# A change to a kernel

A Trainium2 kernel in raw Bass. Each change is traced through the code before it is run; then its result is given, and at the end why.

## The inputs

The reference program's inputs, by name, type and shape:

~~~text
L0_attn_x: float32 [4, 2048, 256]
L0_attn_w_qkv: float32 [768, 256]
L0_attn_w_out: float32 [256, 256]
L0_ffn_w_router: float32 [8, 256]
L0_ffn_w_gate: float32 [512, 256]
L0_ffn_w_down: float32 [8, 256, 512]
L0_c: float32 [4, 256]
L0_wmod: float32 [256, 1536]
~~~

## The kernel

This version passes the check below. Parts that the changes do not touch are left out, as marked.

~~~python
from contextlib import ExitStack
import concourse.bass as bass
from concourse import mybir
F32 = mybir.dt.float32
BF16 = mybir.dt.bfloat16
F32R = mybir.dt.float32r
I32 = mybir.dt.int32
ALU = mybir.AluOpType
ACT = mybir.ActivationFunctionType
AX_X = mybir.AxisListType.X
P = 128
D = 256
DC = D // P
H = 16
DH = D // H
HC = H // DC
VW = 32
SW = DH + 1
# ... lines 19 to 25 left out
GW = GT * P
E = 8
# ... lines 28 to 38 left out
def adaln_block(nc, x, wqkv, wo, wr, wg, wd, c, wmod, out, xe, mod_rows):
    with ExitStack() as ctx:
        def sb(name, shape, dt=F32):
            return ctx.enter_context(nc.sbuf_tensor(name, shape, dt))
        def ps(name):
            return ctx.enter_context(nc.psum_tensor(name, [P, 512], F32))
        def sem(name):
            return ctx.enter_context(nc.semaphore(name))
        X = sb("X", [P, TILES, D])
        QT = sb("QT", [P, 2, DC, GW])
        QM = sb("QM", [P, 2, 2, DC, P])
        KT = sb("KT", [P, 2, DC, GW])
        VA = sb("VA", [P, 2, GT, H, SW])
        hT = sb("hT", [P, 2, DC, GW], F32R)
        N1 = sb("N1", [P, GT, D])
        N2 = sb("N2", [P, GT, D])
        Hrow = sb("Hrow", [P, 2, GT, ROW])
# ... lines 56 to 62 stand in the diff
        og = sb("og", [P, D])
        w_qkv = sb("w_qkv", [P, 2, DC, 3 * D], F32R)
        w_o = sb("w_o", [P, DC, D])
        w_r = sb("w_r", [P, DC, 32])
        lgT = sb("lgT", [P, P])
        w_g = sb("w_g", [P, 2, DC, F], F32R)
        cT = sb("cT", [P, DC, BATCH])
        cS = sb("cS", [P, DC, BATCH])
        saca = sb("saca", [P, 2 * DC, BATCH])
        MB = sb("MB", [P, BATCH, 3, D])
        ident = sb("ident", [P, P])
# ... lines 74 to 80 stand in the diff
        base = sb("base", [P, E])
        eid = sb("eid", [P, E])
        tokf = sb("tokf", [P, GT])
        carry = sb("carry", [P, 4, 2])
        mhalf = sb("mhalf", [P, GT])
        idle = sb("idle", [P, 6])
        erow = sb("erow", [P, 1, D + 4])
        st1 = sb("st1", [P, GT, 6])
        mv1 = sb("mv1", [P, GT, 2])
# ... lines 90 to 99 left out
        den = sb("den", [P, H])
        rden = sb("rden", [P, H])
# ... lines 102 to 123 left out
        with ExitStack() as attention:
            Sm = attention.enter_context(nc.sbuf_tensor("Sm", [P, 2, H, P], F32))
# ... lines 126 to 129 left out
        Smf = Sm[:].rearrange("p a h i -> p (a h i)")
        tmp, sgn = (KT[0:BATCH, 1, i, :].rearrange("p (k d) -> p k d", k=2) for i in range(2))
        wmod_sb = Smf[:, 0:DC * 6 * D].rearrange("p (a n) -> p a n", a=DC)
        KTf = KT[:].rearrange("p a c n -> p (a c n)")
        QTf = QT[:].rearrange("p a c n -> p (a c n)")
# ... lines 135 to 140 left out
        VAf = VA[:].rearrange("p a t h w -> p (a t h w)")
# ... lines 142 to 146 left out
        WD_raw = [N1[:], h2T[:].rearrange("p c n -> p (c n)").rearrange("p (f n) -> p f n", f=FC)]
        WD = [[wq_flat[:, k * 1024:(k + 1) * 1024].rearrange("p (f n) -> p f n", f=FC) for k in range(2)],
              [wq_flat[:, 2048:3072].rearrange("p (f n) -> p f n", f=FC), w_d_lo[:]]]
        Xr = [Hrow[:, i // 2, (i % 2) * 2:(i % 2) * 2 + 2, :] for i in range(4)]
        Xr.append(QTf[:, 0:2 * ROW].rearrange("p (a r) -> p a r", a=2))
        XT = [a.rearrange("p (k c n) -> p k c n", k=2, c=DC)
              for a in (KS[:].rearrange("p k c n -> p (k c n)"), VS[:].rearrange("p k c n -> p (k c n)"))]
        Ys = [EXf[:, i * 512:(i + 1) * 512].rearrange("p (a n) -> p a n", a=2) for i in range(2)]
        bs = [VAf[:, 2048 + i * 16:2064 + i * 16] for i in range(2)]
# ... lines 156 to 163 stand in the diff
        x_in = [sem("x_in0"), sem("x_in1")]
        w_in = sem("w_in")
        wq_in = sem("wq_in")
        wm_in = [sem("wm_in_sa_ca"), sem("wm_in_rest")]
        c_in = sem("c_in")
        init_out = sem("init_out")
        fills = sem("fills")
        consts = sem("consts")
        wipe = sem("wipe")
# ... lines 173 to 179 left out
        dve_setup = sem("dve_setup")
# ... lines 181 to 196 left out
        sm_done = sem("sm_done")
        knt_full = sem("knt_full")
        kn_done = sem("kn_done")
        state_full = sem("state_full")
        sbd_done = sem("sbd_done")
        av_done = sem("av_done")
        ot_done = sem("ot_done")
# ... lines 204 to 208 left out
        at_done = sem("at_done")
        op_full = sem("op_full")
        og_done = sem("og_done")
# ... lines 212 to 239 left out
        wd_hi = sem("wd_hi")
        wd_lo = sem("wd_lo")
        gate_full = sem("gate_full")
        silu_done = sem("silu_done")
        hid_hi = sem("hid_hi")
        hid_lo = sem("hid_lo")
        y_full = sem("y_full")
        meta = sem("meta")
# ... lines 248 to 254 stand in the diff
                eng.wait_ge(s, n)
        def run_slots(eng, slot, early=None):
            for it in (-1, 0, 1):
                for j in range(8):
                    slot(it, j, it * 8 + j)
                    if early and it <= 0:
                        early(8 * it + 8 + j)
            with eng.Fori(2, TILES // 8 - 1) as it:
# ... lines 263 to 269 left out
        def tile_ok(n):
            return 0 <= n < TILES
        def group_ok(n):
            return 0 <= n < GROUPS
        def halves(it, back):
            return (it - back) // 2 if isinstance(it, int) else (it - back) // 2
# ... lines 276 to 278 left out
        def _(sp):
# ... lines 280 to 293 left out
            sp.dma_start(MB[:].rearrange("p b k d -> p b (k d)"),
                         mod_rows[:, 0:3 * D].unsqueeze(0).to_broadcast([P, BATCH, 3 * D])).then_inc(mb_in, 16)
# ... lines 296 to 301 left out
            def leave(i, k):
# ... lines 303 to 306 left out
                at_least(sp, sent[k], i * 128)
                sp.dma_start(Hrow[:, k, :, D + 4:ROW],
                             mod_rows[bass.ds(i // 2, 1), 3 * D:4 * D].unsqueeze(1).to_broadcast([P, GT, D])
# ... lines 310 to 339 left out
                        load_wd(ep, s // BS, n)
                    load_rows(ep, s, 10 * n + s)
            expert_pair(0, 0)
            with sp.Fori(1, E // 2) as ep:
                expert_pair(ep, 1)
        @block.gpsimd
        def _(pool):
            pool.memset(w_r[:], 0.0).then_inc(wr_zero, 1)
# ... lines 348 to 354 stand in the diff
            pool.memset(Sbd[:], 0.0).then_inc(consts, 1)
            pool.memset(mhalf[:], -0.5).then_inc(consts, 1)
            pool.memset(macc[:], 0.0).then_inc(consts, 1)
            pool.memset(e12[:], 1.0).then_inc(consts, 1)
            pool.iota(rev[:], [[-1, E]], base=E, channel_multiplier=0,
                      allow_small_or_imprecise_dtypes=True).then_inc(consts, 1)
            pool.iota(base[:], [[CAP, E]], base=0, channel_multiplier=0,
                      allow_small_or_imprecise_dtypes=True).then_inc(consts, 1)
            pool.iota(eid[:], [[1, E]], base=0, channel_multiplier=0,
                      allow_small_or_imprecise_dtypes=True).then_inc(consts, 1)
            pool.iota(tokf[:], [[P, GT]], base=0, channel_multiplier=1,
# ... lines 366 to 372 stand in the diff
            pool.affine_select(out=tri[:], in_=tri[:], pattern=[[0, 2], [1, P]], compare_op=ALU.is_ge, fill=0.0,
# ... lines 374 to 387 stand in the diff
                pool.tensor_tensor(idle[:, k:k + 1], mhalf[:, 0:1], mhalf[:, 0:1], ALU.add).then_inc(breath, 1)
            def slot_(it, j, n):
                T = it * 8 + j
                G = it * 2 + j // 4
                gn, q, gp, tp = n // 4, j % 4, (j // 4) % 2, j % 2
                leaving = q < 2 and group_ok(gn - 3)
                if leaving and q == 0:
                    at_least(pool, rested, G - 3)
# ... lines 396 to 402 left out
                def modulate():
# ... lines 404 to 406 left out
                    b = halves(it, 0 if gp == 1 else 1)
# ... lines 408 to 421 left out
                if q == 3 and group_ok(gn - 1) and gn != GROUPS:
# ... lines 423 to 430 left out
                if q == 0 and group_ok(gn + 1) and gn >= 0:
# ... lines 432 to 440 left out
                if q == 2 and group_ok(gn - 1) and gn != GROUPS:
                    deviations(rs2, vp2, nm2, nb2, vpe2, pow2, rstd2, G)
                if q == 2 and group_ok(gn + 2):
                    deviations(rs1, vp1, nm1, nb1, vpe1, pow1, rstd1, G + 3)
                if tile_ok(n - 1):
                    pool.wait_ge(og_done, T)
# ... lines 447 to 450 left out
                if q == 2 and group_ok(gn - 1) and gn != GROUPS:
# ... lines 452 to 457 left out
            pool.wait_ge(consts, N_CONST)
# ... lines 459 to 488 left out
        def _(act):
# ... lines 490 to 495 left out
            act.activation(w_qkv[:, 0], w_qkv_raw, ACT.Copy).then_inc(w_hi, 1)
            def early(j):
                if j == 3:
                    act.wait_ge(mod_mm, 1)
                    act.activation(saca[:, 0:DC, :], MA[:, 0:DC * BATCH].rearrange("p (a b) -> p a b", a=DC),
                                   ACT.Copy).then_inc(mod_ev, 1)
                    act.activation(saca[:, DC:2 * DC, :],
                                   MA[:, DC * BATCH:2 * DC * BATCH].rearrange("p (a b) -> p a b", a=DC),
                                   ACT.Copy, bias=1.0).then_inc(mod_ev, 1)
                    act.wait_ge(mod_ev, 2)
                if j == 9:
                    act.wait_ge(w_in, 48)
                    act.activation(w_g[:, 0], w_g_raw, ACT.Copy).then_inc(w_hi, 1)
                if j == 11:
                    act.wait_ge(consts, N_CONST)
                    act.dma_start(xe[:, 0:D + 4].rearrange("(p n) r -> p n r", p=P),
                                  erow[:].to_broadcast([P, SLOTS // P, D + 4])).then_inc(init_out, 16)
            def stage1_transposed(it, G, cidx, bcol):
                N = G + 1
                act.wait_ge(pj_full, 8 * N + 2)
                act.activation(hT_raw[:, cidx, :], PJ[cidx][:], ACT.Identity,
                               scale=saca[:, DC + cidx, bass.ds(bcol, 1)],
                               bias=saca[:, cidx, bass.ds(bcol, 1)]).then_inc(h_raw, 1)
            def stage1_hi(G, cidx):
                N = G + 1
                act.wait_ge(h_raw, 2 * N + cidx + 1)
                act.activation(hT[:, 0, cidx, :], hT_raw[:, cidx, :], ACT.Copy).then_inc(h_hi, 1)
            def stage1_qk(G, m, npar, n_next):
                N = G + 1
                act.wait_ge(pj_full, 8 * N + m + 3)
                if n_next >= 1 or m >= 2:
                    act.wait_ge(phi_done, 4 * N + m - 1)
                if n_next >= 2:
                    act.wait_ge(av_done, 4 * (N - 1))
                dst = QT if m < 2 else KT
                act.activation(EX[:, m % 2, :], PJ[m % 2][:], ACT.Exp)
                act.activation(dst[:, npar, m % 2, :], PJ[m % 2][:], ACT.Relu).then_inc(pj_read, 1)
# ... lines 533 to 535 left out
            def ln2_norm(it, G, gn, gp):
# ... lines 537 to 539 left out
                elif gn >= 2:
# ... lines 541 to 550 left out
            def take(dst, src, s_full, G):
                act.wait_ge(s_full, G - 1)
                act.activation(dst[:], src, ACT.Copy).then_inc(taken, 1)
            def next_tile_queries(T, q, gp, tp, n):
# ... lines 555 to 559 left out
                for odd in range(2):
                    act.activation(QM[:, 1 - tp, odd], QT[:, g1, :, q1 * P:(q1 + 1) * P], ACT.Copy,
                                   scale=parity[:, odd:odd + 1]).then_inc(q_masked, 1)
            def stage1_v(G, u, npar, n_next):
                N = G + 1
                act.wait_ge(pj_full, 8 * N + u + 7)
                if n_next >= 2:
                    act.wait_ge(av_done, 4 * (N - 1))
                act.activation(VA[:, npar, 2 * u:2 * u + 2, :, 0:DH],
                               PJ[u][:].rearrange("p (t h e) -> p t h e", t=2, h=H),
                               ACT.Copy).then_inc(pj_read, 1)
            def slot_(it, j, n):
# ... lines 572 to 574 left out
                npar, nx = 1 - gp, n // 4 + 1
                tp = j % 2
                stage1 = group_ok(nx)
                if q == 1 and group_ok(gn - 2):
                    act.wait_ge(lgt_full, G - 1)
                    act.activation(lgT[:], PJ[1][:, 0:P], ACT.Copy).then_inc(lgt_done, 1)
                if tile_ok(n + 1) and q != 3:
                    next_tile_queries(T, q, gp, tp, n)
                if q == 1 and group_ok(gn - 2):
                    take(lg, lg_ps[:, :, 0:E], lg_full, G)
                if q == 3 and group_ok(gn - 2):
                    take(pos, pos_ps, pos_full, G)
                if q == 0 and group_ok(gn - 2):
                    for cidx in range(DC):
                        act.wait_ge(h2t_full, 2 * (G - 2) + cidx + 1)
                        if gn >= 3:
                            act.wait_ge(lg_full, G - 2)
                        act.activation(h2T[:, cidx, :], PJ[cidx][:], ACT.Copy).then_inc(h2t_done, 1)
# ... lines 593 to 616 stand in the diff
                    act.activation(ATs[:].rearrange("p c i -> p (c i)"), MA[:, 0:D], ACT.Copy).then_inc(at_done, 1)
                if stage1 and q == 0:
                    stage1_hi(G, 1)
                if tile_ok(n + 1) and q == 3:
                    next_tile_queries(T, q, gp, tp, n)
                if tile_ok(n):
# ... lines 623 to 629 stand in the diff
                    ln1_norm(G, gn + 2)
                if stage1:
                    if q == 1:
                        stage1_qk(G, 1, npar, nx)
                    elif q == 2:
                        stage1_qk(G, 3, npar, nx)
                    elif q == 3:
                        stage1_v(G, 1, npar, nx)
                if q == 2 and group_ok(gn - 2):
# ... lines 639 to 642 left out
            act.wait_ge(dve_setup, 2)
            run_slots(act, slot_, early)
            def hidden(ep, s, n):
                S = ep * (2 * BS) + s
                for hh in range(2):
# ... lines 648 to 651 left out
                    f = slice(2 * hh, 2 * hh + 2)
                    act.activation(hid_raw[s % 2][:, f, :], SC[hh].rearrange("p (f n) -> p f n", f=2),
                                   ACT.Silu).then_inc(silu_done, 1)
                    act.wait_ge(silu_done, 2 * S + hh + 1)
                    act.activation(hid[s % 2][0][:, f, :], hid_raw[s % 2][:, f, :], ACT.Copy).then_inc(hid_hi, 1)
            def slots_hi(ep, s, n):
# ... lines 658 to 661 left out
                act.activation(XT[s % 2][:, 0].rearrange("p c n -> p (c n)"), PJ[s % 2][:],
                               ACT.Copy).then_inc(xt_hi, 1)
            def down_hi(ep, k, n):
# ... lines 665 to 667 left out
                act.activation(WD[k][0], WD_raw[k], ACT.Copy).then_inc(wd_hi, 1)
# ... lines 669 to 678 left out
                slots_hi(0, s, s)
            hidden(0, 0, 0)
            for s in range(2 * BS):
                step_b(0, s, s, False)
            with act.Fori(1, E // 2 - 1) as ep:
                for s in range(2 * BS):
                    step_b(ep, s, 10, False)
            for s in range(2 * BS):
                step_b(E // 2 - 1, s, 10, True)
        @block.vector
        def _(dve):
            dve.memset(VA[:], 1.0).then_inc(dve_setup, 1)
            def early(j):
                if j == 0:
                    dve.wait_ge(consts, N_CONST)
# ... lines 694 to 699 stand in the diff
                if j == 4:
                    for cidx in range(DC):
                        dve.wait_ge(h_hi, cidx + 1)
                        dve.tensor_tensor(hT[:, 1, cidx, :], hT_raw[:, cidx, :], hT[:, 0, cidx, :].bitcast(F32),
                                          ALU.subtract).then_inc(h_lo, 1)
                if j == 7:
                    dve.wait_ge(mod_mm, 3)
                    dve.tensor_copy(mod12[:, 0:2, :], OBm).then_inc(gate_fix, 1)
                    dve.tensor_scalar(mod12[:, 2, :], SBm[:, 0, :], 1.0, None, ALU.add)
# ... lines 709 to 712 left out
                    dve.tensor_scalar(sgn, gate, 0.0, 2.0, ALU.is_ge, ALU.mult).then_inc(gate_fix, 1)
# ... lines 714 to 720 left out
            OBm, SBm = (a[0:BATCH, :].rearrange("p (k d) -> p k d", k=2) for a in SC)
            def masked_scores(T, pair, tp, n):
                dve.wait_ge(sc_full[pair], 2 * T + 2)
                if pair == 0 and n >= 2:
                    dve.wait_ge(av_done, T - 1)
                o = Sm[:, tp].rearrange("p (c f) i -> p c (f i)", c=DC)[:, :, 4 * pair * P:(4 * pair + 4) * P]
                dve.tensor_tensor(o.rearrange("p c (k w) -> p c k w", k=2),
                                  SCW[:, 2 * pair:2 * pair + 2, :].rearrange("p k (c w) -> p c k w", c=DC),
# ... lines 729 to 735 stand in the diff
                dve.wait_ge(den_done, T)
                dve.reciprocal(rden[:], den[:]).then_inc(rden_done, 1)
                between()
                dve.wait_ge(rden_done, T)
                at_least(dve, at_full, T - 1)
                dve.tensor_tensor(An[:], on[:, :, 0:DH], rden[:].unsqueeze(2).to_broadcast([P, H, DH]),
                                  ALU.mult).then_inc(an_done, 1)
# ... lines 743 to 749 stand in the diff
                dst = (QT if m < 2 else KT)[:, npar, m % 2, :]
                dve.wait_ge(pj_read, 6 * N + m + 1)
                dve.scalar_tensor_tensor(dst, dst, 1.0, EX[:, m % 2, :], ALU.add, ALU.min).then_inc(phi_done, 1)
            def ln_tail(st, mv, vp, nm, s_ag, s_vp, count):
                for t in range(GT):
                    dve.bn_aggr(mv[:, t, :], st[:, t, :]).then_inc(s_ag, 1)
                dve.wait_ge(s_ag, 4 * count)
                dve.tensor_scalar(nm[:].unsqueeze(2), mv[:, :, 0:1], -1.0, None, ALU.mult)
                dve.tensor_scalar(vp[:].unsqueeze(2), mv[:, :, 1:2], LN_EPS, None, ALU.add).then_inc(s_vp, 1)
            def ln1_stats(it, G, gp):
                L = G + 2
                xi = it + 2 if not isinstance(it, int) else it + 2
# ... lines 762 to 765 left out
            revb = rev[:].unsqueeze(1).to_broadcast([P, GT, E])
            def wide(a):
                return a.unsqueeze(2).to_broadcast([P, GT, E])
            def done(ins):
                ins.then_inc(route, 1)
            def choose(g, k):
# ... lines 772 to 777 left out
                elif k == 1:
                    done(dve.tensor_tensor(lp[:], lg[:], wide(lmax[:]), ALU.subtract))
                elif k == 2:
                    done(dve.tensor_scalar(lp[:], lp[:], -104.0, None, ALU.max))
                elif k == 3:
                    done(dve.scalar_tensor_tensor(cand[:], lp[:], 0.0, revb, ALU.is_equal, ALU.mult))
                elif k == 4:
                    done(dve.tensor_reduce(rk[:, 0, :], cand[:], AX_X, ALU.max))
                elif k == 5:
                    done(dve.tensor_tensor(oh[:, 0], revb, wide(rk[:, 0, :]), ALU.is_equal))
                elif k == 6:
                    done(dve.scalar_tensor_tensor(lp2[:], oh[:, 0], -1.0e30, lp[:], ALU.mult, ALU.add))
                elif k == 7:
                    done(dve.tensor_reduce(m2[:], lp2[:], AX_X, ALU.max))
                elif k == 8:
                    done(dve.tensor_tensor(cand[:], lp2[:], wide(m2[:]), ALU.is_equal))
                elif k == 9:
                    done(dve.tensor_tensor(cand[:], cand[:], revb, ALU.mult))
                elif k == 10:
                    done(dve.tensor_reduce(rk[:, 1, :], cand[:], AX_X, ALU.max))
                elif k == 11:
                    done(dve.tensor_tensor(oh[:, 1], revb, wide(rk[:, 1, :]), ALU.is_equal))
                elif k == 12:
                    done(dve.tensor_tensor(mask[:], oh[:, 0], oh[:, 1], ALU.add))
            def place(it, g, pg, gn, k):
# ... lines 803 to 806 left out
                elif k <= 8:
                    dve.wait_ge(route, NR * g + before_step[k])
                if k == 0:
                    done(dve.tensor_scalar(drop[:], pos[:], float(CAP), BIG, ALU.is_ge, ALU.mult))
                    done(dve.tensor_tensor(pbase[:], pos[:], base[:].unsqueeze(1).to_broadcast([P, GT, E]), ALU.add))
                    done(dve.tensor_reduce(msum[:], mask[:].rearrange("p t e -> p e t"), AX_X, ALU.add))
                    done(dve.tensor_reduce(esum[:], ee[:], AX_X, ALU.add))
                elif k == 1:
# ... lines 815 to 817 left out
                elif k == 2:
                    done(dve.tensor_tensor(pick[:], oh[:], pbase[:].unsqueeze(1).to_broadcast([P, 2, GT, E]),
                                           ALU.mult))
                    done(dve.tensor_tensor(gk[:], e12[:], esum[:].unsqueeze(1).to_broadcast([P, 2, GT]), ALU.mult))
                elif k == 3:
                    done(dve.tensor_reduce(slot[:], pick[:], AX_X, ALU.add))
                elif k == 4:
# ... lines 825 to 828 left out
                elif k == 5:
                    done(dve.tensor_reduce(esum[:], gk[:].rearrange("p k t -> p t k"), AX_X, ALU.add))
                elif k == 6:
                    done(dve.tensor_scalar(esum[:], esum[:], 1e-6, None, ALU.add))
                elif k == 7:
                    done(dve.reciprocal(esum[:], esum[:]))
                elif k == 8:
                    row = Hrow[:, pg].rearrange("p t r -> p r t")
                    done(dve.tensor_tensor(row[:, D:D + 2, :], gk[:],
                                           esum[:].unsqueeze(1).to_broadcast([P, 2, GT]), ALU.mult))
            def place_ids(it, pg):
                row = Hrow[:, pg].rearrange("p t r -> p r t")
                dve.tensor_scalar(row[:, D + 3:D + 4, :], rk[:, 0:1, :], -1.0, float(E), ALU.mult, ALU.add)
                dve.tensor_copy(row[:, D + 2:D + 3, :], tokf[:].unsqueeze(1))
            def slot_(it, j, n):
# ... lines 844 to 846 left out
                npar = 1 - gp
                tp = j % 2
                stage1 = group_ok(gn + 1)
                small = [0]
                hold = [q == 1 and gn == GROUPS]
                def between():
# ... lines 853 to 856 left out
                    if group_ok(gn - 2):
# ... lines 858 to 865 left out
                if tile_ok(n):
                    masked_scores(T, 0, tp, n)
                    masked_scores(T, 1, tp, n)
                if q == 3 and group_ok(gn - 2):
# ... lines 870 to 872 left out
                if tile_ok(n - 1):
                    normalise_heads(T, between)
                if stage1 and q >= 2:
                    phi(G, 2 * q - 3, npar)
                between()
                if q == 2 and group_ok(gn - 1) and gn != GROUPS:
                    ln_tail(st2, mv2, vp2, nm2, ag2, vpe2, G)
                between()
                if tile_ok(n):
                    state(it, T, j)
                between()
                if stage1 and q in (1, 2):
                    phi(G, 2 * (q - 1), npar)
                between()
                if q == 2 and group_ok(gn + 2):
                    ln_tail(st1, mv1, vp1, nm1, ag1, vpe1, G + 3)
                between()
                if tile_ok(n - 1):
                    b = halves(it, 0 if j >= 1 else 1)
                    dve.wait_ge(op_full, T)
                    at_least(dve, x1_done, T - 1)
                    dve.tensor_tensor(og[:], MD[:, 0:D], MB[:, bass.ds(b, 1), 0, :].rearrange("p a d -> p (a d)"),
                                      ALU.mult).then_inc(og_done, 1)
                between()
                if tile_ok(n - 2):
# ... lines 898 to 904 left out
                if q == 1 and group_ok(gn - 1) and gn != GROUPS:
                    dve.wait_ge(bn2, 4 * G)
                if q == 0:
                    if group_ok(gn + 2):
                        ln1_stats(it, G, gp)
                if q == 1 and group_ok(gn + 2):
# ... lines 911 to 920 left out
                if q == 0 and group_ok(gn - 3):
                    dve.tensor_scalar(tokf[:], tokf[:], float(GW), None, ALU.add).then_inc(dve_setup, 1)
# ... lines 923 to 928 left out
            def hidden_lo(S, par):
                for hh in range(2):
                    f = slice(2 * hh, 2 * hh + 2)
# ... lines 932 to 934 left out
            def slot_meta(ep, s, n):
                S, par = ep * (2 * BS) + s, s % 2
                t = bs[par]
                first, other, wa, wb, w = (t[:, 2 * i:2 * i + 2].unsqueeze(2) for i in range(5))
# ... lines 939 to 944 left out
                dve.tensor_copy(desti[par][:].unsqueeze(2), row[:, :, D + 2:D + 3]).then_inc(meta, 1)
# ... lines 946 to 952 left out
            def weighted_rows(ep, s):
# ... lines 954 to 956 left out
                for a in range(2):
                    dve.scalar_tensor_tensor(Ys[par][:, a, :], (MA, MD)[par][:, a * D:(a + 1) * D],
# ... lines 959 to 978 left out
        def _(pe):
            mm = pe.matmul
            pe.wait_ge(c_silu, 1)
            pe.wait_ge(wm_in[0], 16)
            for m in range(2 * DC):
                for k in range(DC):
                    last = mm(MA[:, m * BATCH:(m + 1) * BATCH], wmod_sb[:, k, m * P:(m + 1) * P], cS[:, k, 0:BATCH],
                              start=(k == 0), stop=(k == DC - 1))
            last.then_inc(mod_mm, 1)
            pe.wait_ge(dve_setup, 2)
            pe.wait_ge(consts, N_CONST)
            def modulation(hh):
                if hh == 0:
                    pe.wait_ge(wm_in[1], 16)
                for k in range(DC):
                    last = mm(SC[hh][0:BATCH, :], cS[:, k, :], wmod_sb[:, k, (2 + 2 * hh) * D:(4 + 2 * hh) * D],
# ... lines 995 to 997 left out
                if j == 4:
                    modulation(0)
                if j == 6:
                    modulation(1)
                if j == 7:
                    pe.wait_ge(w_in, 48)
            def scores(T, q, gp, tp):
                if isinstance(T, int) and T == 0:
# ... lines 1006 to 1012 stand in the diff
                        rows = slice(32 * r, 32 * r + 32)
                        last = mm(SCW[:, r, cc * 2 * P:(cc + 1) * 2 * P], KT[rows, gp, cc, q * P:(q + 1) * P],
# ... lines 1015 to 1068 stand in the diff
                last.then_inc(at_full, 1)
            def out_product(T):
                pe.wait_ge(at_done, T)
                for cc in range(DC):
                    last = mm(MD[:, 0:D], ATs[:, cc, :], w_o[:, cc, :], start=(cc == 0), stop=(cc == DC - 1))
                last.then_inc(op_full, 1)
            def stage1_transposes(G, gn):
                N = G + 1
                pe.wait_ge(n1_ready, 4 * N + 4)
                at_least(pe, pj_read, 6 * N)
                if group_ok(gn - 2):
                    pe.wait_ge(h2t_done, 2 * (G - 2) + 2)
                for cc in range(DC):
                    for t in range(GT):
                        last = pe.transpose(PJ[cc][:, t * P:(t + 1) * P], N1[:, t, cc * P:(cc + 1) * P], ident[:])
                    last.then_inc(pj_full, 1)
            def stage1_qk(G, m):
                N = G + 1
                if isinstance(G, int) and N == 0 and m == 0:
                    pe.wait_ge(w_lo, 1)
                if m == 0:
                    pe.wait_ge(h_raw, 2 * N + 2)
                    pe.wait_ge(h_lo, 2 * N + 2)
                elif m >= 2:
                    pe.wait_ge(pj_read, 6 * N + m - 1)
                for cc in range(DC):
                    for i, (hp, wp) in enumerate(SPLIT):
                        last = mm(PJ[m % 2][:], w_qkv[:, wp, cc, m * P:(m + 1) * P], hT[:, hp, cc, :],
                                  start=(cc + i == 0), stop=(cc == DC - 1 and i == len(SPLIT) - 1))
                last.then_inc(pj_full, 1)
            def stage1_v(G, u):
                N = G + 1
                pe.wait_ge(pj_read, 6 * N + 3 + u)
                for t in range(2):
                    for cc in range(DC):
                        for i, (hp, wp) in enumerate(SPLIT):
                            last = mm(PJ[u][:, t * D:(t + 1) * D],
                                      hT[:, hp, cc, (2 * u + t) * P:(2 * u + t + 1) * P],
                                      w_qkv[:, wp, cc, 2 * D:3 * D], start=(cc + i == 0),
                                      stop=(cc == DC - 1 and i == len(SPLIT) - 1))
                last.then_inc(pj_full, 1)
            def h2_transposes(G, gn, hp):
# ... lines 1111 to 1113 left out
                if group_ok(gn):
# ... lines 1115 to 1117 left out
                for cc in range(DC):
                    for t in range(GT):
                        row = N1[:, t, :] if gn == GROUPS + 1 else Hrow[:, hp, t, 0:D]
                        last = pe.transpose(PJ[cc][:, t * P:(t + 1) * P], row[:, cc * P:(cc + 1) * P], ident[:])
                    last.then_inc(h2t_full, 1)
            def logits(G, stage1):
                if stage1:
                    pe.wait_ge(h_raw, 2 * (G + 1) + 2)
                pe.wait_ge(h2t_done, 2 * (G - 2) + 2)
                for cc in range(DC):
                    for t in range(GT):
                        last = mm(PJ[1][32 * t:32 * t + 32, 0:P], w_r[:, cc, :], h2T[:, cc, t * P:(t + 1) * P],
                                  start=(cc == 0), stop=(cc == DC - 1), skip_group_check=True)
                last.then_inc(lgt_full, 1)
            def logit_rows(G):
                pe.wait_ge(lgt_done, G - 1)
                pe.transpose(PJ[1][:, P:2 * P], lgT[:], ident[:]).then_inc(lg_full, 1)
            def positions(G, T, n):
                g = G - 2
                pe.wait_ge(route, NR * g + 13)
                if group_ok(n // 4 + 1):
                    pe.wait_ge(pj_read, 6 * (G + 1) + 4)
                all_ = pos_ps
                mm(all_, before[:], mask[:], start=True, stop=True, skip_group_check=True)
                for t in range(GT - 1):
                    mm(all_[:, t + 1:GT, :], ones[:], mask[:, t:t + 1, :].to_broadcast([P, GT - 1 - t, E]),
                       start=False, stop=True, skip_group_check=True)
                mm(all_, ones[:], macc[:].unsqueeze(1).to_broadcast([P, GT, E]), start=False, stop=True,
                   skip_group_check=True).then_inc(pos_full, 1)
            def slot_(it, j, n):
                T = it * 8 + j
                G = it * 2 + j // 4
                gn, q, gp = n // 4, j % 4, (j // 4) % 2
                tp = j % 2
                stage1 = group_ok(gn + 1)
                if tile_ok(n):
                    scores(T, q, gp, tp)
                if q == 1 and group_ok(gn - 2):
# ... lines 1156 to 1165 stand in the diff
                    elif q == 2:
# ... lines 1167 to 1185 stand in the diff
                    if q == 1:
                        if group_ok(gn - 2):
                            pe.wait_ge(taken, 2 * (G - 2) + 1)
                        stage1_qk(G, 1)
                    elif q == 2:
                        stage1_qk(G, 3)
                    elif q == 3:
                        if group_ok(gn - 2):
                            pe.wait_ge(taken, 2 * (G - 2) + 2)
                        stage1_v(G, 1)
                if q == 0 and group_ok(gn - 2):
                    logits(G, stage1)
# ... lines 1198 to 1200 left out
            def slot_columns(ep, s, n):
# ... lines 1202 to 1205 left out
                for cc in range(DC):
                    for a in range(2):
                        last = pe.transpose(PJ[par][:, cc * BW + a * P:cc * BW + (a + 1) * P],
                                            Xr[s % BS][:, a, cc * P:(cc + 1) * P], ident[:])
                last.then_inc(xt_full, 1)
            def gate(ep, s, n):
                S, par = ep * (2 * BS) + s, s % 2
                pe.wait_ge(xt_lo, S + 1)
                for hh in range(2):
                    if n >= 1:
                        pe.wait_ge(silu_done, 2 * (S - 1) + hh + 1)
                    for f in (2 * hh, 2 * hh + 1):
                        for cc in range(DC):
                            for i, (wp, xp) in enumerate(SPLIT):
                                last = mm(SC[hh][:, (f % 2) * BW:(f % 2 + 1) * BW],
                                          w_g[:, wp, cc, f * P:(f + 1) * P], XT[par][:, xp, cc, :],
                                          start=(cc + i == 0), stop=(cc == DC - 1 and i == len(SPLIT) - 1))
                    last.then_inc(gate_full, 1)
            def down(ep, s, n):
# ... lines 1225 to 1230 left out
                for a in range(2):
                    for f in range(FC):
                        for i, (hp, wp) in enumerate(SPLIT):
                            last = mm((MA, MD)[par][:, a * D:(a + 1) * D], hid[par][hp][:, f, a * P:(a + 1) * P],
# ... lines 1235 to 1237 left out
            def step_b(ep, s, n, last):
                for ahead, part in ((2, slot_columns), (1, gate)):
                    if not (last and s + ahead >= 2 * BS):
                        part(*((ep, s + ahead) if s + ahead < 2 * BS else (ep + 1, s + ahead - 2 * BS)), n + ahead)
# ... lines 1242 to 1278 left out
~~~

## The check

Each version is built for the chip and then run in the instruction-level simulator with its race detector on. The run must end, and the outputs must be finite and agree with the reference within bounds. A version can fail by a data race, a semaphore race, a deadlock, NaN or inf, wrong values, a read of memory that it has not written, or a refusal by the build. The simulator fills memory that was never written with NaN and refuses most reads of bytes that still belong to an earlier tile.

## Change 1, to the kernel above

~~~diff
--- before.py
+++ after.py
@@ -56,7 +56,7 @@
         h2T = sb("h2T", [P, DC, GW])
         EX = sb("EX", [P, 2, GW])
         Kn = sb("Kn", [P, 2, D])
-        Sbd = sb("Sbd", [P, H, VW])
+        Sbd = sb("Sbd", [P, DC, 2, VW])
         OTs = sb("OTs", [P, GT, P])
         An = sb("An", [P, H, DH])
         ATs = sb("ATs", [P, DC, P])
@@ -74,7 +74,7 @@
         tri = sb("tri", [P, 2, P])
         before = sb("before", [P, P], BF16)
         ones = sb("ones", [P, P], BF16)
-        headmask = sb("headmask", [P, H, SW])
+        headmask = sb("headmask", [P, DC * 2, SW])
         pairmask = sb("pairmask", [P, GT])
         parity = sb("parity", [P, 2])
         rev = sb("rev", [P, E])
@@ -156,8 +156,10 @@
         desti = [sb(f"desti{i}", [P, 2], I32) for i in range(2)]
         PJ = [ps("PJ0"), ps("PJ1")]
         SCW = ctx.enter_context(nc.psum_tensor("SCW", [P, 4, 512], F32))
-        MA, MD, *SC = (SCW[:, k, :] for k in range(4))
-        OB = ps("OB")
+        SC = [SCW[:, k, :] for k in range(2)]
+        KR, MA = SCW[:, 2, :], SCW[:, 3, :]
+        OB = SCW[:, 0:2, 0:DC * P].rearrange("p b (c i) -> p b c i", c=DC)
+        MD = ps("MD")
         SB = ps("SB")
         lg_ps = PJ[1][:, P:2 * P].rearrange("p (t w) -> p t w", t=GT)
         pos_ps = PJ[1][:, 0:GT * E].rearrange("p (t e) -> p t e", t=GT)
@@ -248,7 +250,7 @@
         ys_done = sem("ys_done")
         y_sent = [sem("y_sent0"), sem("y_sent1")]
         stored = sem("stored")
-        N_CONST = 16
+        N_CONST = 15
         block = ctx.enter_context(nc.Block())
         def at_least(eng, s, n):
             if not (isinstance(n, int) and n <= 0):
@@ -348,7 +350,6 @@
             pool.memset(erow[:], 0.0).then_inc(fills, 1)
             pool.memset(ident[:], 1.0).then_inc(fills, 1)
             pool.memset(tri[:], 1.0).then_inc(fills, 1)
-            pool.memset(headmask[:], 1.0).then_inc(fills, 1)
             pool.memset(pairmask[:], 1.0).then_inc(fills, 1)
             pool.memset(before[:], 1.0).then_inc(fills, 1)
             pool.memset(ones[:], 1.0).then_inc(consts, 1)
@@ -366,7 +367,7 @@
                       allow_small_or_imprecise_dtypes=True).then_inc(consts, 1)
             pool.iota(carry[:], [[0, 4], [-1, 2]], base=1, channel_multiplier=0,
                       allow_small_or_imprecise_dtypes=True).then_inc(consts, 1)
-            pool.wait_ge(fills, 6)
+            pool.wait_ge(fills, 5)
             pool.memset(erow[:, :, D + 2:D + 3], BIG).then_inc(consts, 1)
             pool.affine_select(out=ident[:], in_=ident[:], pattern=[[-1, P]], compare_op=ALU.is_equal, fill=0.0,
                                base=0, channel_multiplier=1).then_inc(consts, 1)
@@ -374,14 +375,9 @@
                                base=0, channel_multiplier=-1).then_inc(consts, 1)
             pool.affine_select(out=before[:], in_=before[:], pattern=[[1, P]], compare_op=ALU.is_gt, fill=0.0,
                                base=0, channel_multiplier=-1).then_inc(consts, 1)
-            hm = headmask[:].rearrange("p (c s) w -> p c s w", c=DC)
-            pool.affine_select(out=hm, in_=hm, pattern=[[0, DC], [-DH, HC], [0, SW]], compare_op=ALU.is_ge,
-                               fill=0.0, base=0, channel_multiplier=1).then_inc(wipe, 1)
             pool.affine_select(out=pairmask[:], in_=pairmask[:], pattern=[[-2 * DH, GT]], compare_op=ALU.is_ge,
                                fill=0.0, base=0, channel_multiplier=1).then_inc(wipe, 1)
-            pool.wait_ge(wipe, 2)
-            pool.affine_select(out=hm, in_=hm, pattern=[[0, DC], [DH, HC], [0, SW]], compare_op=ALU.is_ge,
-                               fill=0.0, base=DH - 1, channel_multiplier=-1).then_inc(consts, 1)
+            pool.wait_ge(wipe, 1)
             pool.affine_select(out=pairmask[:], in_=pairmask[:], pattern=[[2 * DH, GT]], compare_op=ALU.is_ge,
                                fill=0.0, base=DH - 1, channel_multiplier=-1).then_inc(consts, 1)
             def breather(k):
@@ -593,24 +589,25 @@
                 if q == 0 and gn == GROUPS + 1:
                     act.wait_ge(sent[gp], 128 * (GROUPS // 2 - 1))
                     act.activation(Hrow[:, gp, :, 0:D], N1[:], ACT.Copy).then_inc(last_rows, 1)
+                if stage1:
+                    if q == 1:
+                        stage1_qk(G, 0, npar, nx)
+                    elif q == 2:
+                        stage1_qk(G, 2, npar, nx)
+                    elif q == 3:
+                        stage1_v(G, 0, npar, nx)
+                if stage1 and q == 0:
+                    bcol = halves(it, 0) if gp == 0 else halves(it, -1)
+                    if isinstance(bcol, int):
+                        bcol = max(bcol, 0)
+                    stage1_transposed(it, G, 0, bcol)
                 if tile_ok(n):
                     act.wait_ge(knt_full, T + 1)
                     at_least(act, state_full, T - 1)
-                    act.activation(Kn[:, tp, :], MA[:, 0:D], ACT.Copy).then_inc(kn_done, 1)
-                if stage1:
-                    if q == 0:
-                        bcol = halves(it, 0) if gp == 0 else halves(it, -1)
-                        if isinstance(bcol, int):
-                            bcol = max(bcol, 0)
-                        stage1_transposed(it, G, 0, bcol)
-                        stage1_transposed(it, G, 1, bcol)
-                        stage1_hi(G, 0)
-                    elif q == 1:
-                        stage1_qk(G, 0, npar, nx)
-                    elif q == 2:
-                        stage1_qk(G, 2, npar, nx)
-                    else:
-                        stage1_v(G, 0, npar, nx)
+                    act.activation(Kn[:, tp, :], KR[:, 0:D], ACT.Copy).then_inc(kn_done, 1)
+                if stage1 and q == 0:
+                    stage1_transposed(it, G, 1, bcol)
+                    stage1_hi(G, 0)
                 if tile_ok(n - 1):
                     act.wait_ge(at_full, T)
                     at_least(act, op_full, T - 1)
@@ -623,7 +620,7 @@
                     act.wait_ge(av_done, T + 1)
                     if n >= 1:
                         act.wait_ge(on_full, T)
-                    act.activation(OTs[:].rearrange("p a i -> p (a i)"), OB[:], ACT.Copy).then_inc(ot_done, 1)
+                    act.activation(OTs[:].rearrange("p (c b) i -> p b c i", c=DC), OB, ACT.Copy).then_inc(ot_done, 1)
                 if q == 2 and group_ok(gn - 1):
                     ln2_norm(it, G, gn, gp)
                 if q == 3 and group_ok(gn + 2):
@@ -694,6 +691,10 @@
                     dve.tensor_reduce(parity[:, 0:1], pairmask[:], AX_X, ALU.add).then_inc(gate_fix, 1)
                     dve.wait_ge(gate_fix, 1)
                     dve.tensor_scalar(parity[:, 1:2], parity[:, 0:1], -1.0, 1.0, ALU.mult, ALU.add).then_inc(dve_setup, 1)
+                    dve.wait_ge(dve_setup, 2)
+                    for cc in range(DC):
+                        dve.tensor_copy(headmask[:, 2 * cc:2 * cc + 2, :],
+                                        parity[:].unsqueeze(2).to_broadcast([P, 2, SW])).then_inc(dve_setup, 1)
                 if j == 2:
                     dve.wait_ge(w_hi, 1)
                     dve.tensor_tensor(w_qkv[:, 1], w_qkv_raw, w_qkv[:, 0].bitcast(F32), ALU.subtract).then_inc(w_lo, 1)
@@ -729,7 +730,7 @@
                                   tri[:].rearrange("p k i -> p (k i)").unsqueeze(1).unsqueeze(1)
                                   .to_broadcast([P, DC, 2, 2 * P]), ALU.mult).then_inc(sm_done, 1)
             def normalise_heads(T, between):
-                on = MD.rearrange("p (h w) -> p h w", h=H)
+                on = MD[:].rearrange("p (h w) -> p h w", h=H)
                 dve.wait_ge(on_full, T)
                 dve.tensor_scalar(den[:].unsqueeze(2), on[:, :, DH:DH + 1], DEN_EPS, None, ALU.max).then_inc(den_done, 1)
                 between()
@@ -743,7 +744,10 @@
             def state(it, T, j):
                 keep_it = carry[:].rearrange("p a b -> p (a b)")[:, bass.ds(it, 1)] if j == 7 else 1.0
                 dve.wait_ge(state_full, T + 1)
-                dve.scalar_tensor_tensor(Sbd[:, :, 0:SW], SB[:, 0:H * SW].rearrange("p (h w) -> p h w", h=H),
+                if isinstance(T, int) and T == 0:
+                    dve.wait_ge(dve_setup, 4)
+                dve.scalar_tensor_tensor(Sbd[:].rearrange("p c s w -> p (c s) w")[:, :, 0:SW],
+                                         SB[:, 0:DC * 2 * SW].rearrange("p (h w) -> p h w", h=DC * 2),
                                          keep_it, headmask[:], ALU.mult, ALU.mult).then_inc(sbd_done, 1)
             def phi(G, m, npar):
                 N = G + 1
@@ -1006,7 +1010,7 @@
                     pe.wait_ge(gate_fix, 3)
                 pe.wait_ge(q_masked, 2 * T + 2)
                 at_least(pe, sm_done, 2 * T)
-                at_least(pe, og_done, T - 1)
+                at_least(pe, ot_done, T)
                 at_least(pe, at_done, T - 1)
                 for cc in range(DC):
                     for r in range(4):
@@ -1015,54 +1019,51 @@
                                   QM[rows, tp, :, cc, :], start=True, stop=True)
                         if cc == DC - 1:
                             last.then_inc(sc_full[r // 2], 1)
-            def head_rows(T, n):
+            def head_rows(T):
                 pe.wait_ge(ot_done, T)
-                if tile_ok(n):
-                    pe.wait_ge(sm_done, 2 * T + 1)
-                else:
-                    pe.wait_ge(og_done, T - 1)
+                at_least(pe, og_done, T - 1)
                 for i in range(4):
                     last = pe.transpose(MD[:, i * P:(i + 1) * P], OTs[:, i, :], ident[:])
                 last.then_inc(on_full, 1)
-            def key_rows(T, q, gp):
+            def from_state(T, q, gp):
+                at_least(pe, sbd_done, T)
                 pe.wait_ge(sm_done, 2 * T + 1)
                 for cc in range(DC):
-                    last = pe.transpose(MA[:, cc * P:(cc + 1) * P], KT[:, gp, cc, q * P:(q + 1) * P], ident[:])
+                    for r in range(4):
+                        rows, half = slice(32 * r, 32 * r + 32), slice(64 * (r % 2), 64 * (r % 2) + 64)
+                        mm(OB[half, r // 2, cc, :], Sbd[rows, cc, :, :].rearrange("p s w -> p (s w)"),
+                           QT[rows, gp, cc, q * P:(q + 1) * P], start=(cc == 0), stop=False, skip_group_check=True)
+            def key_rows(T, q, gp):
+                pe.wait_ge(sm_done, 2 * T + 2)
+                for cc in range(DC):
+                    last = pe.transpose(KR[:, cc * P:(cc + 1) * P], KT[:, gp, cc, q * P:(q + 1) * P], ident[:])
                 last.then_inc(knt_full, 1)
-            def from_state(T, q, gp):
-                at_least(pe, ot_done, T)
-                at_least(pe, sbd_done, T)
-                for i in range(4):
-                    mm(OB[:, i * P:(i + 1) * P], Sbd[:, 4 * i:4 * i + 4, :].rearrange("p h w -> p (h w)"),
-                       QT[:, gp, i // 2, q * P:(q + 1) * P], start=(i == 0), stop=False, skip_group_check=True)
             def from_tile(T, G, q, gp, tp, part):
                 if q == 0 and part == 0:
                     pe.wait_ge(pj_read, 6 * G + 6)
-                pe.wait_ge(sm_done, 2 * T + 1 + part)
-                for i in (part, part + 2):
+                for cc in range(DC):
                     for a in range(4):
-                        h = 4 * i + a
-                        last = mm(OB[32 * a:32 * a + SW, i * P:(i + 1) * P], VA[:, gp, q, h, :], Sm[:, tp, h, :],
+                        h = cc * HC + 4 * part + a
+                        last = mm(OB[32 * a:32 * a + SW, part, cc, :], VA[:, gp, q, h, :], Sm[:, tp, h, :],
                                   start=False, stop=(part == 1), skip_group_check=True)
                 if part == 1:
                     last.then_inc(av_done, 1)
             def add_to_state(T, q, gp, tp, j):
                 pe.wait_ge(kn_done, T + 1)
-                both = SB[:, 0:H * SW]
                 if j == 0:
-                    mm(both.rearrange("p (h w) -> p h w", h=H), ident[:], Sbd[:, :, 0:SW], start=True, stop=False,
+                    at_least(pe, sbd_done, T)
+                    mm(SB[:, 0:DC * 2 * SW].rearrange("p (h w) -> p h w", h=DC * 2), ident[:],
+                       Sbd[:, :, :, 0:SW].rearrange("p c s w -> p (c s) w"), start=True, stop=False,
                        skip_group_check=True)
                 for cc in range(DC):
-                    last = mm(SB[:, cc * HC * SW:(cc + 1) * HC * SW].rearrange("p (h w) -> p h w", h=HC),
-                              Kn[:, tp, cc * P:(cc + 1) * P], VA[:, gp, q, cc * HC:(cc + 1) * HC, 0:SW],
-                              start=False, stop=True, skip_group_check=True)
+                    for r in range(4):
+                        last = mm(SB[32 * r:32 * r + 32, cc * 2 * SW:(cc + 1) * 2 * SW],
+                                  Kn[:, tp, cc * P + 32 * r:cc * P + 32 * r + 32],
+                                  VA[:, gp, q, cc * HC + 2 * r:cc * HC + 2 * r + 2, :].rearrange("p s w -> p (s w)"),
+                                  start=False, stop=True, skip_group_check=True)
                 last.then_inc(state_full, 1)
-            def attention_columns(T, n):
+            def attention_columns(T):
                 pe.wait_ge(an_done, T)
-                if tile_ok(n):
-                    pe.wait_ge(kn_done, T + 1)
-                else:
-                    pe.wait_ge(at_done, T - 1)
                 a = An[:].rearrange("p h e -> p (h e)")
                 for cc in range(DC):
                     last = pe.transpose(MA[:, cc * P:(cc + 1) * P], a[:, cc * P:(cc + 1) * P], ident[:])
@@ -1156,10 +1157,6 @@
                     logit_rows(G)
                 if q == 0 and group_ok(gn - 2):
                     h2_transposes(G, gn, gp)
-                if tile_ok(n):
-                    from_state(T, q, gp)
-                if q == 3 and group_ok(gn - 2):
-                    positions(G, T, n)
                 if stage1:
                     if q == 1:
                         stage1_qk(G, 0)
@@ -1167,19 +1164,22 @@
                         stage1_qk(G, 2)
                     elif q == 3:
                         stage1_v(G, 0)
+                if q == 3 and group_ok(gn - 2):
+                    positions(G, T, n)
                 if tile_ok(n - 1):
-                    head_rows(T, n)
+                    head_rows(T)
                 if tile_ok(n):
-                    key_rows(T, q, gp)
+                    from_state(T, q, gp)
                 if stage1 and q == 0:
                     stage1_transposes(G, gn)
                 if tile_ok(n):
+                    key_rows(T, q, gp)
                     from_tile(T, G, q, gp, tp, 0)
-                    add_to_state(T, q, gp, tp, j)
                 if tile_ok(n - 1):
-                    attention_columns(T, n)
+                    attention_columns(T)
                 if tile_ok(n):
                     from_tile(T, G, q, gp, tp, 1)
+                    add_to_state(T, q, gp, tp, j)
                 if tile_ok(n - 1):
                     out_product(T)
                 if stage1:
~~~

### Trace

1. Hunks in order.
   - `Sbd` shrinks to [P,2,2,32] and `headmask` to [P,4,17].
   - PSUM: SC is SCW banks 0-1, KR bank 2, MA bank 3. OB is the first 256 columns of banks 0-1, and MD is its own tensor.
   - `N_CONST` goes 16 to 15, fills 6 to 5, wipe 2 to 1. Pool's headmask work is removed.
   - ACT: first-half stage 1 moves before the Kn copy, Kn reads KR, and the OTs copy is 4-D.
   - DVE: headmask is built from `parity` with two more `dve_setup` increments. `state` is smaller and waits for 4 at T=0.
   - PE: `scores` waits `ot_done`; `from_state` becomes eight K=32 matmuls; `add_to_state` becomes eight M=32 matmuls; other waits and the slot order change.

2. Counts. Consts left: ones, Sbd, mhalf, macc, e12, rev, base, eid, tokf and carry make 10; erow, ident, tri, before and pairmask make 15. Fills left: erow, ident, tri, pairmask, before, which is 5. One `wipe` increment remains and the wait is 1. All agree. PSUM is PJ 2 + SCW 4 + MD 1 + SB 1 = 8 banks. SBUF shrinks.

3. Does the new headmask hold the right values? `pairmask[p,t]` is 1 for 32t <= p <= 32t+15, so `parity[:,0]` is 1 on even 16-row blocks and `parity[:,1]` is its complement. `headmask[:, 2cc+s, :]` is `parity[:, s]`. The reader waits `dve_setup` 2 before the copies, which bring it to 4, and `state` at T=0 waits 4. The early hook with j=0 belongs to slot n=-8, so it precedes T=0. The mask is written before use and keeps each row's own head.

4. Layout of the state. `add_to_state` puts K-rows 32r..32r+31 of chunk cc against V heads cc*8+2r+s, into SB columns cc*34+s*17. The output is 32 partitions by 34 columns, and VA's (s w) is contiguous because SW=17 is the whole row. At j=0 the identity matmul covers all 68 columns with start=True, so every later start=False accumulates. `state` reads [P,4,17] from one PSUM operand and writes [P,4,17]; shapes agree and all operands start at partition 0.

5. Layout of the output. `from_state` at (cc,r) writes partitions 64*(r%2)+32s+w of bank r//2, so head cc*8+2r+s lands at part r//2, a = 2*(r%2)+s. `from_tile` uses h = cc*8+4*part+a at `OB[32*a..., part, cc]`. These are equal. OTs index c*2+b is the old i, so `head_rows` reads head 4i+a as before. Sbd columns 17..31 stay at the memset zero, so rows 17..31 of each quadrant are written as finite zeros.

6. Accumulation bits. Does a start in `from_state` wipe another group? With cc=0, r=0 clears bank 0 quadrants 0-1, r=1 bank 0 quadrants 2-3, r=2 and r=3 likewise in bank 1. The cc=1 matmuls find clear bits and overwrite columns 128-255. `from_tile` then adds. The Trainium skill's PSUM page gives exactly this bank × quadrant region, so nothing is lost.

7. Do row tiles collide? Row tiles 0 and 1 share bank 0, but at column positions 0 and 64, hence disjoint quadrants; tiles 0 and 2 share columns but use different banks. The PSUM page reports the measured error for one bank × quadrant, and also quotes a vendor warning that different row tiles cannot access a bank at once, which is broader. The measured form is avoided; the broader reading leaves some risk. `add_to_state` uses full rows and disjoint column tiles, which that page allows.

8. Banks 0-1 over a tile. Scores(T) are read by the pair-0 mask (`sm_done` 2T+1), then `from_state` waits 2T+1 and overwrites. DVE may read banks 2-3 meanwhile, which are separate. ACT copies OB after `av_done` T+1. `scores(T+1)` waits `ot_done` T+1. For T=0, `ot_done` 0 is skipped, and `gate_fix` 3 protects the modulation reads of SC. Closed.

9. Banks 2-3. `key_rows` waits `sm_done` 2T+2, covering pair 1, then writes KR; `add_to_state` waits `kn_done` T+1 before the PE reaches the next scores. `attention_columns(T)` writes MA after that same 2T+2 wait; `scores(T+1)` waits `at_done` T. On the drain slot n=TILES no scores are issued, and `out_product(T-1)` already waited `at_done` T-1. The removed `from_tile` wait is covered by `key_rows`, which precedes both parts.

10. MD. `head_rows(T)` waits `og_done` T-1. DVE's last read increments `an_done` T; `attention_columns` waits it, and `out_product` follows `at_done` T. Dropping `og_done` from `scores` is right, since MD left SCW.

11. VA after the move: `add_to_state` now reads VA after the `av_done` increment that ACT's `stage1_v` waits for (4*(N-1)). Can ACT overwrite VA early? `stage1_v` for group N also waits `pj_full` 8N+7, posted by PE in slot q=3 of group N-1, four slots after the last reader. PE matmuls complete in program order by the TensorE page. Closed. Kn is held by `state_full` T-1. SB's overwrite by `add_to_state(T)` follows `sbd_done` T in `from_state`.

12. Deadlock. PE posts first-half stage 1 before `key_rows`, and ACT now takes first-half stage 1 before Kn, in the same order. At q=0 `stage1_transposes` needs `h2t_done`, which ACT posts earlier in the slot. At q=3 `stage1_v(0)` needs `pj_read` 6N+3 from slot q=2; `positions` needs 6N+4, also from q=2, and route 13, whose last steps are partly left out. ACT then takes `pos` before its `stage1_v(0)`. DVE: masked scores, normalise (needs `on_full`, from `head_rows`), then `state`, whose `state_full` T+1 follows `attention_columns` and so `an_done` T, which DVE posted before. `ot_done` T comes from the previous slot. `out_product` needs `at_done` T, which ACT posts after Kn and the second transposed copy. No cycle.

13. `dve_setup` also counts the `tokf` additions. Would a left-out wait be met two increments early? Printed waits at 2 precede all that and hold. Apart from the wait for 4 in `state`, any wait on later counts is left out. Even so, `tokf` is written in q=0, and by the next slot DVE has waited on its own later `den_done`. ScalarE and VectorE queues are strict FIFO, but the Trainium skill does not say that a later completion alone covers an earlier write, so a small doubt remains.

14. Expert phase: `gate` writes SC after PE waited `ot_done` TILES in the last `head_rows`. `down` writes MA after `at_done`; its first MD guard is left out. `SC`, `MA` and `MD` slice as before.

15. Weighing: the riskiest new access is `from_state` writing into banks that hold the scores, closed by `pe.wait_ge(sm_done, 2 * T + 1)` and the `ot_done` wait in `scores`. No printed line shows a failure; doubts are the shared `dve_setup` count and row tiles within a bank. The forecast is a pass.

Verdict before the run: it passes the check (chance of passing: 77 in 100).

### Result

The version passed the check.

## Why change 1 passed

A near version deadlocked:

~~~text
DeadlockException: Deadlock detected!
simulate(): machine quiescent with 29 timeline(s) still parked — deadlock:
  core 0 I-1488: parked on SemWait { wait: SyncWait { sync_type: semaphore, id: 119, ant_name: Some("dve_setup"), wait_mode: sem_ge_imm, wait_value: Some(2), wait_reg: None }, receive_overhead_ns: 4 }
  core 0 I-3320: parked on SemWait { wait: SyncWait { sync_type: semaphore, id: 119, ant_name: Some("dve_setup"), wait_mode: sem_ge_imm, wait_value: Some(2), wait_reg: None }, receive_overhead_ns: 7 }
[cut]
~~~

From that version to this one:

~~~diff
--- before.py
+++ after.py
@@ -686,8 +686,4 @@
         def _(dve):
             dve.memset(VA[:], 1.0).then_inc(dve_setup, 1)
-            dve.wait_ge(dve_setup, 2)
-            for cc in range(DC):
-                dve.tensor_copy(headmask[:, 2 * cc:2 * cc + 2, :],
-                                parity[:].unsqueeze(2).to_broadcast([P, 2, SW])).then_inc(dve_setup, 1)
             def early(j):
                 if j == 0:
@@ -696,4 +692,8 @@
                     dve.wait_ge(gate_fix, 1)
                     dve.tensor_scalar(parity[:, 1:2], parity[:, 0:1], -1.0, 1.0, ALU.mult, ALU.add).then_inc(dve_setup, 1)
+                    dve.wait_ge(dve_setup, 2)
+                    for cc in range(DC):
+                        dve.tensor_copy(headmask[:, 2 * cc:2 * cc + 2, :],
+                                        parity[:].unsqueeze(2).to_broadcast([P, 2, SW])).then_inc(dve_setup, 1)
                 if j == 2:
                     dve.wait_ge(w_hi, 1)
~~~

The place most easily broken is where the new `headmask` copies stand. They read `parity`, and `parity[:, 1:2]` is written only in DVE's `early`, under `if j == 0`, by the `tensor_scalar` that also makes the second `dve_setup` increment; the first is the memset of `VA`.

The passing version puts `dve.wait_ge(dve_setup, 2)` directly after that `tensor_scalar`, so the increment it needs is already ahead of it on the same queue. The copies then raise the count to 4, and `state` waits for 4 at T=0 before it reads `headmask`.

The near version placed the wait and the copies before `early` was defined, right after the memset. DVE then waited for 2 with only one increment issued; the other stood behind the wait on its own queue. PE's `pe.wait_ge(dve_setup, 2)` and ACT's `act.wait_ge(dve_setup, 2)` need the same count.

The message shows I-1488 and I-3320 parked on `dve_setup` with value 2; it does not name their engines, so assigning one to DVE's own wait is likely only. The rule comes from the code: a wait cannot precede, on the same in-order engine, the only increment that can satisfy it.

The trace in hindsight. The forecast was right. Step 3 decided it: it put the wait for 2, the copies and the wait for 4 in one order, though it did not say that both increments behind the 2 stand ahead of that wait on DVE's own queue. Its count of 2 then 4 recomputes correctly, as do the 15 constants and 8 banks.

One sentence of step 13 is too wide: `normalise_heads` runs only under `if tile_ok(n - 1)`, so after the `tokf` additions of the drain slots no `den_done` wait follows in the next slot. Step 7's doubt over row tiles in one bank is settled for the simulator only; the chip is not run. Step 13's doubt over `dve_setup` rested on left-out lines, and the pass shows that the checker found no race there. Steps 12 and 14 also leaned partly on left-out route steps and the first MD guard.

To carry over. When setup work that waits on a count is moved to another engine, check that every increment the wait needs is issued before it on that engine's own queue or by an engine that does not depend on it before issuing that increment.
